# A change to a kernel

A Trainium2 kernel in raw Bass. Each change is traced through the code before it is run; then its result is given, and at the end why.

## The inputs

The reference program's inputs, by name, type and shape:

~~~text
L0_attn_x: float32 [4, 1024, 128]
L0_attn_c_attn_w: float32 [384, 128]
L0_attn_c_attn_b: float32 [384]
L0_attn_q2l_w: float32 [32, 8]
L0_attn_q2l_b: float32 [32]
L0_attn_kv2l_w: float32 [32, 8]
L0_attn_kv2l_b: float32 [32]
L0_attn_l2o_w: float32 [8, 32]
L0_attn_l2o_b: float32 [8]
L0_attn_wqk_w: float32 [32, 32]
L0_attn_wqk_b: float32 [32]
L0_attn_cproj_w: float32 [128, 128]
L0_attn_cproj_b: float32 [128]
L0_ffn_router_w: float32 [8, 128]
L0_ffn_w1: float32 [8, 128, 256]
L0_ffn_w2: float32 [8, 256, 128]
L0_c: float32 [4, 128]
L0_wmod: float32 [128, 768]
L1_attn_norm_w: float32 [128]
L1_attn_W1: float32 [128, 128]
L1_attn_W2: float32 [128, 128]
L1_attn_Wlast: float32 [128, 128]
L1_attn_conv_w: float32 [128, 3]
L1_attn_conv_b: float32 [128]
L1_attn_A: float32 [64]
L1_attn_Bw: float32 [64, 128]
L1_attn_Bb: float32 [64]
L1_attn_Cw: float32 [128, 64]
L1_attn_Cb: float32 [128]
L1_attn_Dw: float32 [128, 128]
L1_attn_Db: float32 [128]
L1_attn_dw: float32 [64, 128]
L1_attn_db: float32 [64]
L1_ffn_gate_weight: float32 [8, 128]
L1_ffn_W1: float32 [8, 128, 512]
L1_ffn_b1: float32 [8, 512]
L1_ffn_W2: float32 [8, 512, 128]
L1_ffn_b2: float32 [8, 128]
L1_ffn_Ws1: float32 [128, 512]
L1_ffn_bs1: float32 [512]
L1_ffn_Ws2: float32 [512, 128]
L1_ffn_bs2: float32 [128]
L1_c: float32 [4, 128]
L1_wmod: float32 [128, 768]
L2_attn_W_qkv: float32 [128, 3072]
L2_attn_W_out: float32 [1024, 128]
L2_ffn_W_fc: float32 [512, 128]
L2_ffn_W_proj: float32 [128, 512]
L2_c: float32 [4, 128]
L2_wmod: float32 [128, 768]
L3_attn_Wq: float32 [1024, 128]
L3_attn_Wk: float32 [256, 128]
L3_attn_Wv: float32 [256, 128]
L3_attn_Wo: float32 [128, 1024]
L3_ffn_weight: float32 [128, 128]
L3_ffn_aux_weight1: float32 [128, 128]
L3_ffn_aux_weight2: float32 [128, 128]
L3_ffn_bias: float32 [128]
L3_c: float32 [4, 128]
L3_wmod: float32 [128, 768]
~~~

## The kernel

This version passes the check below. Parts that the changes do not touch are left out, as marked.

~~~python
from contextlib import ExitStack
import numpy as np
import concourse.bass as bass
from concourse import mybir
F32, BF16, I32, U32, F32R = (mybir.dt.float32, mybir.dt.bfloat16, mybir.dt.int32, mybir.dt.uint32,
                             mybir.dt.float32r)
ALU, ACT, AX = mybir.AluOpType, mybir.ActivationFunctionType, mybir.AxisListType.X
ds = bass.ds
P = 128
B, T, C = 4, 1024, 128
NT = T // P
NTILES = B * NT
CHUNK = 512
NCH = T // CHUNK
# ... lines 15 to 19 left out
EXPERTS = 8
# ... lines 21 to 42 left out
def wait_apart(eng, sem, value):
    eng.wait_ge(sem, value)
    eng.sem_inc(APART["sem"], 1)
LN_SEMS = "ln_stats ln_aggr ln_eps ln_rstd ln_xn ln_tr hT_ready"
def open_ln(nc, ctx, t, tag):
    open_sb(nc, ctx, t, **{
        "ln_st" + tag: ([P, NT, 6], F32), "ln_mv" + tag: ([P, NT, 2], F32), "ln_ve" + tag: ([P, NT], F32),
        "ln_rs" + tag: ([P, NT], F32), "xn" + tag: ([P, NT, C], F32)})
    for n in ("ln_st", "ln_mv", "ln_ve", "ln_rs", "xn"):
# ... lines 52 to 63 left out
def ln_vector_scale(nc, dve, t, b):
    dve.wait_ge(t.ln_rstd, b + 1)
    for j in range(NT):
        nc.vector.tensor_scalar(t.xn[:, j, :], t.x[:, ds(b * NT + j, 1), :], t.ln_mv[:, j, 0:1],
# ... lines 68 to 73 left out
def ln_tensor_transpose(nc, pe, t, b):
    for j in range(NT):
        if j % 4 == 0:
            pe.wait_ge(t.ln_xn, b * NT + (j + 4))
        mm = nc.tensor.transpose(t.ps_t[j // 4][:, (j % 4) * P:(j % 4 + 1) * P], t.xn[:, j, :], t.ident[:, :])
        if j % 4 == 3:
            mm.then_inc(t.ln_tr, 1)
def ln_vector_modulate(nc, dve, t, b, layer, scale, shift, hT):
    for c in range(NCH):
        dve.wait_ge(t.ln_tr, b * NCH + (c + 1))
        nc.vector.tensor_scalar(hT[c], t.ps_t[c][:, :], t.modT[:, ds(b + (layer * 6 + scale) * B, 1)],
                                t.modT[:, ds(b + (layer * 6 + shift) * B, 1)], ALU.mult, ALU.add)\
            .then_inc(t.hT_ready, 1)
def setup(nc, t, dram, weights):
    with ExitStack() as ctx:
# ... lines 89 to 93 left out
        with nc.Block() as block:
# ... lines 95 to 105 left out
            def _(pool):
                nc.gpsimd.memset(t.minus_half[:, :], -0.5).then_inc(t.id_zero, 1)
                nc.gpsimd.memset(t.ones[:, :], 1.0).then_inc(t.id_zero, 1)
                for m in (t.ident, t.tri):
                    nc.gpsimd.memset(m[:, :], 0.0).then_inc(t.id_zero, 1)
                pool.wait_ge(t.id_zero, 4)
                nc.gpsimd.affine_select(out=t.ident[:, :], in_=t.ident[:, :], compare_op=ALU.not_equal, fill=1.0, base=0,
# ... lines 113 to 120 left out
            def _(pe):
                pe.wait_ge(t.sil_done, 1)
                pe.wait_ge(t.wmod_loaded, 16)
                for l in range(LAYERS):
                    for j in range(6):
                        at = (l * 6 + j) * B
                        mm = nc.tensor.matmul(t.ps_o[0][:, at:at + B], t.wmod[:, l, j * C:(j + 1) * C],
# ... lines 128 to 130 left out
                for n in range(LAYERS * B):
# ... lines 132 to 134 left out
                    ps = t.ps_t[n % 2]
                    for i, j in enumerate((GA, GB) + ((SA, CA) if l == 1 else ())):
# ... lines 137 to 140 left out
            def _(dve):
# ... lines 142 to 146 left out
                for l in range(LAYERS):
                    for j in range(6):
                        at = (l * 6 + j) * B
                        nc.vector.tensor_scalar(t.modT[:, at:at + B], t.ps_o[0][:, at:at + B],
                                                1.0 if j in (CA, CB) else 0.0, None, ALU.add).then_inc(t.mod_done, 1)
                for n in range(LAYERS * B):
                    l, b = n // B, n % B
                    ps = t.ps_t[n % 2]
# ... lines 155 to 166 left out
                            .then_inc(t.mod_done, 1)
                    dve.wait_ge(t.abs_done, n + 1)
                    nc.vector.scalar_tensor_tensor(out=t.gate_rows[:, n, :], in0=t.g_abs[:, :], scalar=0.25,
                                                   in1=t.g_sign[:, :], op0=ALU.max, op1=ALU.mult)\
                        .then_inc(t.rows_done, 1)
# ... lines 172 to 183 stand in the diff
    chunks_of = [[c for c, (j, _, _) in enumerate(chunks) if j == i] for i in range(NT)]
    NQ = len(chunks)
    turns = [(i, k, min(2, i + 1 - k)) for i in range(NT) for k in range(0, i + 1, 2)]
    turns_of = [[c for c, (j, _, _) in enumerate(turns) if j == i] for i in range(NT)]
# ... lines 188 to 193 stand in the diff
            "hT" + tag: ([P, T], F32), "wbuf" + tag: ([P, 3 * C], F32),
            "qT" + tag: ([P, 2, T], F32), "kT" + tag: ([P, 2, T], F32), "vv" + tag: ([P, 2, NT, C], F32),
            "sc" + tag: ([P, SLOTS, H, T], F32), "pT" + tag: ([P, 2, NT * H, 2 * P], F32),
            "oT" + tag: ([P, groups * T], F32), "mask" + tag: ([P, CHUNK], F32),
            "low" + tag: ([P, SLOTS * H], F32), "low0" + tag: ([P, SLOTS * H], F32),
            "rsum" + tag: ([P, SLOTS * H], F32), "rinv" + tag: ([P, SLOTS * H], F32),
            "att_out" + tag: ([P, C], F32), "table_in" + tag: ([P, 1], F32)})
        for n in "hT wbuf qT kT vv sc pT oT mask low low0 rsum rinv att_out table_in".split():
            t[n] = t[n + tag]
        open_sems(nc, ctx, t, f"att{layer}_", LN_SEMS + " w_here unit_done kq_read v_read table_here mask_zero mask_here "
# ... lines 204 to 211 stand in the diff
            else:
                pe.wait_ge(t.kq_read, KQ_READ[u])
        def units_at(n, s):
            return [(n, kind, c) for kind, c in UNITS_OF[n] if UNIT_AT[kind, c] == s]
        def last_unit(n):
# ... lines 217 to 222 stand in the diff
            return slice(h * D, (h + 1) * D)
        def over_batches(start, group, finish, eng):
            start()
            for b in range(B):
                next_b = b + 1 if b + 1 < B else None
                for g in range(groups):
                    group(b * groups + g, g, g % 2, g == 0, g == groups - 1, next_b if g >= groups - 2 else None)
                finish(b, next_b)
        with nc.Block() as block:
            @block.sync
            def _(sp):
                sp.sem_inc(t.unit_done, 1)
                for n in range(B * groups):
                    sp.wait_ge(t.unit_done, (MADE[last_unit(n - 1)] if n else 0) + 1)
                    sp.dma_start(t.wbuf[:, :], w_dram[n % groups, :, :]).then_inc(t.w_here, 16)
# ... lines 238 to 247 left out
            def _(pe):
                def unit(u, ps):
                    n, kind, c = u
                    if kind == "v":
                        for j in range(4):
                            mm = nc.tensor.matmul(ps[:, j * C:(j + 1) * C], t.hT[:, c * CHUNK + j * P:c * CHUNK + (j + 1) * P],
                                                  t.wbuf[:, 2 * C:3 * C], start=True, stop=True)
                    else:
                        w = 0 if kind == "q" else C
                        mm = nc.tensor.matmul(ps, t.wbuf[:, w:w + C], t.hT[:, c * CHUNK:(c + 1) * CHUNK],
                                              start=True, stop=True)
                    mm.then_inc(t.unit_done, 1)
                def unit_ahead(u, next_b):
                    n, kind, c = u
                    if (kind, c) == UNITS_OF[n][0]:
# ... lines 263 to 270 stand in the diff
                        await_unit_read(pe, (n, "q", i // 4))
                    pe.wait_ge(t.ev_done, n * (2 * NQ) + (2 * c - 2 + EV0))
                    for h in range(H):
                        mm = nc.tensor.matmul(SCORES[c % 2][h][:, 0:k1 - k0], t.qT[half(h), side, i * P:(i + 1) * P],
                                              t.kT[half(h), kv_side(n), k0:k1], start=True, stop=True)
                    mm.then_inc(t.qk_done, 1)
                def turn(n, c):
# ... lines 278 to 292 stand in the diff
                    for k in range(K):
                        q0 = 0 if k < K - 1 else P
                        for h in range(H):
                            mm = nc.tensor.matmul(VALUES[half(h), q0:2 * P], t.vv[:, kv_side(n), k, half(h)],
# ... lines 297 to 309 stand in the diff
                    wait_apart(pe, t.hT_ready, NCH)
                    pe.wait_ge(t.w_here, 16)
                    for k, (u, ps) in enumerate(first_units()):
                        if k >= 4:
                            await_unit_read(pe, ORDER[k - 4])
                        unit(u, ps)
                    for kind in "qv":
                        await_unit_read(pe, (0, kind, 1))
                    for i in range(3):
                        scores(0, chunks_of[i][0], 0)
                def group(n, g, side, first, last, next_b):
                    more = not last or next_b is not None
                    for s in range(NT):
                        tr = turns_of[s]
                        m, i = at(n, s + 3)
                        qk = chunks_of[i] if s + 3 < NT or more else []
# ... lines 326 to 333 stand in the diff
                            unit_ahead(u, next_b if last else None)
                        for c in tr[2:4]:
                            turn(n, c)
                        for c in qk:
                            scores(m, c, qk_side)
                        if s % 2 and s >= 3:
                            values(n, (s - 3) // 2)
                        elif s == 1 and not first:
                            values(n - 1, PAIRS - 1)
                def finish(b, next_b):
                    n = b * groups + (groups - 1)
# ... lines 345 to 352 stand in the diff
                        for q in range(groups):
                            mm = nc.tensor.matmul(t.ps_o[i % 2][:, 0:C], t.oT[:, q * T + i * P:q * T + (i + 1) * P],
                                                  t.w_out[layer][:, q, :], start=(q == 0), stop=(q == groups - 1))
                        mm.then_inc(t.out_done, 1)
                over_batches(start, group, finish, pe)
            @block.vector
            def _(dve):
                def evacuate(n, c):
                    i, k0, k1 = chunks[c]
                    wait_apart(dve, t.qk_done, n * NQ + (c + 1))
                    if k0:
                        wait_apart(dve, t.ev_done, n * (2 * NQ) + (2 * c + EV0))
# ... lines 365 to 384 left out
                def take_output(n, g, j):
                    dve.wait_ge(t.pv_done, n * PAIRS + (j + 1 + PV0))
                    nc.vector.tensor_copy(t.oT[:, ds(g * T + j * 2 * P, 2 * P)], VALUES[:, 0:2 * P]).then_inc(t.o_done, 1)
                def unit(u, ps):
                    n, kind, c = u
                    if kind == "v":
                        dve.wait_ge(t.unit_done, MADE[u] + 1)
                        nc.vector.tensor_copy(t.vv[:, kv_side(n), 4 * c:4 * c + 4, :], ps.rearrange("p (j c) -> p j c", c=C))\
# ... lines 393 to 399 stand in the diff
                def residual(b, i):
                    dve.wait_ge(t.out_done, b * NT + (i + 1))
                    nc.vector.tensor_tensor(t.att_out[:, :], t.ps_o[i % 2][:, 0:C], t.gate_rows[:, ds(b + layer * B, 1), 0:C],
                                            ALU.mult).then_inc(t.scaled_done, 1)
                    dve.wait_ge(t.scaled_done, b * NT + (i + 1 + SC0))
# ... lines 405 to 407 left out
                def start():
                    dve.sem_inc(t.ev_done, EV0)
                    dve.sem_inc(t.o_done, O0)
                    dve.sem_inc(t.pv_done, PV0)
                    dve.sem_inc(t.scaled_done, SC0)
                    ln_vector_normalise(nc, dve, t, 0)
                    ln_vector_modulate(nc, dve, t, 0, layer, CA, SA,
                                       [t.hT[:, c * CHUNK:(c + 1) * CHUNK] for c in range(NCH)])
                    for u, ps in first_units():
                        unit(u, ps)
# ... lines 418 to 421 left out
                def group(n, g, side, first, last, next_b):
                    more = not last or next_b is not None
                    for s in range(NT):
# ... lines 425 to 427 left out
                            row_scale(*at(n, s + 1))
                        if s % 2 == 0 and (s >= 4 or not first):
                            take_output(*((n, g, (s - 4) // 2) if s >= 4 else (n - 1, g - 1, (s + 4) // 2)))
                        if last and next_b is not None and s < 2:
                            norm_ahead(next_b, s)
# ... lines 433 to 439 stand in the diff
                            if s == 1:
                                ln_vector_stats(nc, t, next_b)
                            elif s == 2:
                                ln_vector_aggregate(nc, dve, t, next_b)
                            elif s == 4:
                                ln_vector_scale(nc, dve, t, next_b)
                def finish(b, next_b):
                    n = b * groups + (groups - 1)
                    take_output(n, groups - 1, PAIRS - 2)
                    take_output(n, groups - 1, PAIRS - 1)
# ... lines 450 to 453 left out
            def _(act):
                def exponential(n, i, h):
                    r, w = (i % SLOTS) * H + h, (i + 1) * P
                    act.wait_ge(t.ev_done, n * (2 * NQ) + (2 * chunks_of[i][-1] + h + 1 + EV0))
                    nc.scalar.activation(t.sc[:, i % SLOTS, h, 0:w], t.sc[:, i % SLOTS, h, 0:w], ACT.Exp,
                                         bias=t.low[:, r:r + 1], scale=-1.0, accum_out=t.rsum[:, r:r + 1])\
                        .then_inc(t.exp_done, 1)
                def copy(n, c):
                    i, k, m = turns[c]
# ... lines 463 to 469 stand in the diff
                    cols = slice(c * CHUNK, (c + 1) * CHUNK)
                    if kind != "v":
                        act.wait_ge(t.unit_done, MADE[u] + 1)
                    if kind == "q":
                        nc.scalar.mul(t.qT[:, n % 2, cols], ps, -D ** -0.5).then_inc(t.kq_read, 1)
# ... lines 475 to 481 stand in the diff
                    for i in range(2):
                        for h in range(H):
                            exponential(0, i, h)
                def group(n, g, side, first, last, next_b):
                    more = not last or next_b is not None
                    for s in range(NT):
                        tr = turns_of[s]
                        m, i = at(n, s + 2)
                        exp = s + 2 < NT or more
                        for c in tr[0:2]:
                            copy(n, c)
                        if exp:
                            exponential(m, i, 0)
                        for c in tr[2:4]:
                            copy(n, c)
# ... lines 497 to 503 stand in the diff
COMPOSING = "ca_w ca_b bd_q bd_kv bd_o rot qlb kvlb_col l2ob cprojT cpb_rows"
LQ, LRQ, LK, LRK, LV = range(5)
def compose_latent(nc, t):
    H = 4
    with ExitStack() as ctx:
        open_sb(nc, ctx, t, rep=([P, H + 1, P], F32))
        open_sems(nc, ctx, t, "lat_", "products_done rep_done bias_done rot_done sums_done const_ready")
        with nc.Block() as block:
            @block.vector
            def _(dve):
# ... lines 514 to 518 left out
                nc.vector.tensor_scalar(t.lat_b[:, 0:4], t.ps_o[0][:, 0:4], t.qlb[:, 0:1], None, ALU.add)\
                    .then_inc(t.bias_done, 1)
                nc.vector.tensor_scalar(t.lat_b[:, 4:12], t.ps_o[0][:, 4:12], t.kvlb_col[:, 0:1], None, ALU.add)\
                    .then_inc(t.bias_done, 1)
                nc.vector.tensor_copy(t.w_out[0][:, :, :], t.ps_t[0][:, :].rearrange("p (g c) -> p g c", c=C))\
# ... lines 524 to 527 left out
                for part, plain, turned in ((0, LQ, LRQ), (1, LK, LRK), (2, LV, None)):
# ... lines 529 to 531 left out
                    if turned is not None:
# ... lines 533 to 537 left out
                nc.vector.tensor_copy(t.lat_b[:, 12:20], t.ps_o[1][:, 0:8]).then_inc(t.const_ready, 1)
                nc.vector.tensor_tensor(t.out_b_rows[:, :], t.ps_t[1][:, 0:C], t.cpb_rows[:, :], ALU.add)\
                    .then_inc(t.const_ready, 1)
            @block.tensor
            def _(pe):
# ... lines 543 to 546 left out
                for part, bd in ((0, t.bd_q), (1, t.bd_kv), (2, t.bd_kv)):
                    for g in range(H):
                        nc.tensor.matmul(t.ps_o[0][:, part * H + g:part * H + g + 1], bd[:, g * P:(g + 1) * P],
                                         t.ca_b[:, part:part + 1], start=True, stop=True)
                for g in range(H):
                    mm = nc.tensor.matmul(t.ps_t[0][:, g * C:(g + 1) * C], t.bd_o[:, g * P:(g + 1) * P], t.cprojT[:, :],
# ... lines 553 to 556 left out
                nc.tensor.matmul(t.ps_o[1][:, 0:8], t.rot[:, :], t.lat_b[:, 0:8], start=True, stop=True)
                nc.tensor.matmul(t.ps_t[1][:, 0:C], t.rep[:, H, :], t.cprojT[:, :], start=True, stop=False)
                for g in range(H):
                    mm = nc.tensor.matmul(t.ps_t[1][:, 0:C], t.rep[:, g, :], t.w_out[0][:, g, :], start=False, stop=(g == H - 1))
                mm.then_inc(t.sums_done, 1)
def latent_attention(nc, t):
    H, D, G = 4, LATENT_DIM, 4
    UNITS = [(kind, c) for c in range(NCH) for kind in ("q", "rq", "k", "rk", "w", "v")]
    NU = len(UNITS)
    UNITS_AT = {s: (2 * s - 4, 2 * s - 3) for s in range(2, NT)}
# ... lines 567 to 570 left out
    chunks_of = [[c for c, (j, _, _) in enumerate(chunks) if j == i] for i in range(NT)]
    NQ = len(chunks)
    turns = [(i, k) for i in range(NT) for k in range(i + 1)]
    turns_of = [[c for c, (j, _) in enumerate(turns) if j == i] for i in range(NT)]
    NTC = len(turns)
    def at(n, i):
        return (n, i) if i < NT else (n + 1, i - NT)
    def split(s):
        tr = turns_of[s]
        cut = (len(tr) + 1) // 2
        return tr[:cut], UNITS_AT.get(s, ())[0:1], tr[cut:], UNITS_AT.get(s, ())[1:2]
    ring = []
    for s in range(NT):
        early, u0, late, u1 = split(s)
        ring += [("turn", c) for c in early] + [("unit", u) for u in u0] + [("turn", c) for c in late] + [("unit", u) for u in u1]
    place = {entry: k for k, entry in enumerate(ring)}
    assert len(ring) % 3 == 0
    with ExitStack() as ctx:
        open_ln(nc, ctx, t, tag)
        open_sb(nc, ctx, t, **{
            "hT" + tag: ([P, T], F32), "qT" + tag: ([P, 2, T], F32), "kT" + tag: ([P, 2, T], F32),
# ... lines 592 to 596 left out
        for n in "hT qT kT vv sc pT oT mask rope low low0 rsum rinv oR table_in".split():
            t[n] = t[n + tag]
        open_sems(nc, ctx, t, "att0_", LN_SEMS + " unit_done rope_read side_read rope_q rope_k table_here mask_zero mask_here "
                  "qk_done ev_done exp_done tr_done copied pv_done rinv_done spread_done oR_done o_done "
                  "out_done biased_done scaled_done x_done")
        SCORES = [t.ps_s[h // 2][:, (h % 2) * CHUNK:(h % 2 + 1) * CHUNK] for h in range(H)]
        RING, VALUES = (t.ps_t[0], t.ps_t[1], t.ps_o[1]), t.ps_o[0]
        EV0, CP0, PV0, OR0, OT0, SC0 = 4, 2, 1, 1, 2, 1
# ... lines 605 to 610 left out
        def await_unit_read(pe, n, u):
            kinds = ["wv".find(kind) >= 0 for kind, _ in UNITS[:u + 1]]
            if kinds[u]:
                pe.wait_ge(t.side_read, n * SIDE_UNITS + kinds.count(True))
            else:
                pe.wait_ge(t.rope_read, n * ROPE_UNITS + kinds.count(False))
        def bank_of(kind, c):
            return RING[place[kind, c] % 3]
        def await_bank(pe, n, kind, c, units):
            k, m = place[kind, c] - 3, n
            while k >= 0 and ring[k][0] == "unit" and not units:
                k -= 3
            if k < 0:
                k, m = k % 3 + len(ring) - 3, n - 1
            what, c = ring[k]
            if what == "unit":
                await_unit_read(pe, m + 1, c)
            else:
                pe.wait_ge(t.copied, n * NTC + (c + 1 + CP0 - (0 if m is n else NTC)))
# ... lines 630 to 636 left out
        with nc.Block() as block:
            @block.tensor
            def _(pe):
                def unit(n, g, u, ps):
                    kind, c = UNITS[u]
                    cols = slice(c * CHUNK, (c + 1) * CHUNK)
                    if kind == "v":
                        for j in range(4):
                            mm = nc.tensor.matmul(ps[:, j * C:(j + 1) * C], t.hT[:, c * CHUNK + j * P:c * CHUNK + (j + 1) * P],
                                                  t.w_lat[:, g, LV, :], start=True, stop=True)
                    elif kind == "w":
                        pe.wait_ge(t.rope_q, n * NCH + (c + 1))
                        mm = nc.tensor.matmul(ps, t.wqk_bd[:, :], t.rope[:, 0, :], start=True, stop=True)
                    else:
                        part = {"q": LQ, "rq": LRQ, "k": LK, "rk": LRK}[kind]
                        mm = nc.tensor.matmul(ps, t.w_lat[:, g, part, :], t.hT[:, cols], start=True, stop=True)
                    mm.then_inc(t.unit_done, 1)
                def unit_ahead(n, g, u, next_b):
                    if u == 0 and next_b is not None:
                        pe.wait_ge(t.hT_ready, next_b * NCH + NCH)
                    await_bank(pe, n, "unit", u, True)
                    unit(n + 1, g, u, bank_of("unit", u))
                def scores(n, c, side):
                    i, k0, k1 = chunks[c]
                    if k0 == 0 and i in (0, 4):
                        await_unit_read(pe, n, UNITS.index(("w", i // 4)))
                        pe.wait_ge(t.rope_k, n * NCH + (i // 4 + 1))
                    pe.wait_ge(t.ev_done, n * (H * NQ) + (H * c + EV0))
# ... lines 665 to 668 left out
                def turn(n, c, units):
                    i, k = turns[c]
                    if k == 0:
                        pe.wait_ge(t.exp_done, n * (NT * H) + H * (i + 1))
                    await_bank(pe, n, "turn", c, units)
                    for h in range(H):
                        mm = nc.tensor.transpose(bank_of("turn", c)[:, h * P:(h + 1) * P], row(i, h, k * P, (k + 1) * P),
                                                 t.ident[:, :])
                    mm.then_inc(t.tr_done, 1)
                def values(n, i, side, ahead=None):
                    pe.wait_ge(t.copied, n * NTC + (turns_of[i][-1] + 1 + CP0))
                    if i in (0, 4):
                        await_unit_read(pe, n, UNITS.index(("v", i // 4)))
                    pe.wait_ge(t.oR_done, n * NT + (i + OR0))
                    if ahead is not None:
                        pe.wait_ge(t.hT_ready, ahead)
                    for k in range(i + 1):
                        for h in range(H):
                            mm = nc.tensor.matmul(VALUES[quarter(h), 0:P], t.vv[:, side, k, quarter(h)],
# ... lines 688 to 690 left out
                    for h in range(H):
                        r = (i % 2) * H + h
                        mm = nc.tensor.matmul(VALUES[quarter(h), P:2 * P], t.rinv[:, r:r + 1].to_broadcast([P, D]),
                                              t.ident[:, :], start=True, stop=True)
                    mm.then_inc(t.spread_done, 1)
                def norm_ahead(n, b, c):
                    if c:
                        pe.wait_ge(t.hT_ready, b * NCH + c)
                    pe.wait_ge(t.oR_done, n * NT + (c + OR0))
                    pe.wait_ge(t.ln_xn, b * NT + 4 * (c + 1))
                    for j in range(4):
                        mm = nc.tensor.transpose(VALUES[:, j * P:(j + 1) * P], t.xn[:, 4 * c + j, :], t.ident[:, :])
                    mm.then_inc(t.ln_tr, 1)
                def start():
                    ln_tensor_transpose(nc, pe, t, 0)
                    wait_apart(pe, t.hT_ready, NCH)
                    for u in range(NU):
                        if u >= 4:
                            await_unit_read(pe, 0, u - 4)
                        unit(0, 0, u, SCORES[u % 4])
                    for u in range(NU - 4, NU):
                        await_unit_read(pe, 0, u)
                    scores(0, chunks_of[0][0], 0)
                    scores(0, chunks_of[1][0], 0)
                def group(n, g, side, first, last, next_b):
                    more = not last or next_b is not None
                    for s in range(NT):
# ... lines 718 to 725 left out
                        normed = last and next_b is not None
                        if s >= 1:
                            values(n, s - 1, side, next_b * NCH + s if normed and s < 3 else None)
                        elif not first:
                            values(n - 1, NT - 1, 1 - side)
                        if first and s == 0:
                            pe.wait_ge(t.scaled_done, n * 2 + SC0)
                        for c in early:
                            turn(n, c, more)
# ... lines 735 to 740 left out
                        for c in late:
                            turn(n, c, more)
                        for u in u1:
                            unit_ahead(n, (g + 1) % G, u, next_b if last else None)
                def finish(b, next_b):
# ... lines 746 to 750 left out
                    if next_b is not None:
                        await_unit_read(pe, n + 1, NU - 1)
                    else:
                        pe.wait_ge(t.copied, n * NTC + (NTC + CP0))
                    for i in range(NT):
                        if i >= 2:
                            pe.wait_ge(t.biased_done, b * NT + (i - 1))
                        for q in range(G):
                            mm = nc.tensor.matmul(t.ps_o[i % 2][:, 0:C], t.oT[:, q * T + i * P:q * T + (i + 1) * P],
# ... lines 760 to 763 left out
            def _(dve):
                def evacuate(n, c):
                    i, k0, k1 = chunks[c]
                    wait_apart(dve, t.qk_done, n * NQ + (c + 1))
                    if k0:
                        wait_apart(dve, t.ev_done, n * (H * NQ) + (H * c + EV0))
# ... lines 770 to 783 left out
                def take_output(n, i):
                    dve.wait_ge(t.spread_done, n * NT + (i + 1))
                    dve.wait_ge(t.o_done, n * NT + (i - 1 + OT0))
                    nc.vector.tensor_copy(t.oR[:, i % 2, :], VALUES[:, 0:2 * P]).then_inc(t.oR_done, 1)
                def unit(n, g, u, ps):
                    kind, c = UNITS[u]
                    if kind in "wv":
                        return
                    part = ("q", "rq", "k", "rk").index(kind)
                    b = (0, 12, 4, 16)[part] + g
                    table = (t.cos, t.sin)[part % 2]
                    dve.wait_ge(t.unit_done, n * NU + (u + 1))
                    if kind == "k":
                        dve.wait_ge(t.rope_k, n * NCH + c)
                    nc.vector.scalar_tensor_tensor(out=t.rope[:, part, :], in0=ps, scalar=t.lat_b[:, b:b + 1],
                                                   in1=table[:, c * CHUNK:(c + 1) * CHUNK], op0=ALU.add, op1=ALU.mult)\
                        .then_inc(t.rope_read, 1)
                def norm_ahead(b, c):
                    dve.wait_ge(t.ln_tr, b * NCH + (c + 1))
                    nc.vector.tensor_scalar(t.hT[:, c * CHUNK:(c + 1) * CHUNK], VALUES[:, :],
                                            t.modT[:, ds(b + CA * B, 1)], t.modT[:, ds(b + SA * B, 1)], ALU.mult, ALU.add)\
                        .then_inc(t.hT_ready, 1)
                def residual(b, i):
                    dve.wait_ge(t.out_done, b * NT + (i + 1))
                    nc.vector.tensor_tensor(t.xn[:, 0, :], t.ps_o[i % 2][:, 0:C], t.out_b_rows[:, :], ALU.add)\
                        .then_inc(t.biased_done, 1)
                    dve.wait_ge(t.biased_done, b * NT + (i + 1))
                    nc.vector.tensor_tensor(t.xn[:, 0, :], t.xn[:, 0, :], t.gate_rows[:, ds(b, 1), 0:C], ALU.mult)\
                        .then_inc(t.scaled_done, 1)
                    dve.wait_ge(t.scaled_done, b * NT + (i + 1 + SC0))
                    nc.vector.tensor_tensor(t.x[:, ds(b * NT + i, 1), :], t.x[:, ds(b * NT + i, 1), :],
                                            t.xn[:, 0, :].unsqueeze(1), ALU.add).then_inc(t.x_done, 1)
                    dve.wait_ge(t.x_done, b * NT + (i + 1))
                def start():
                    dve.wait_ge(t.x_loaded, 16)
                    dve.sem_inc(t.ev_done, EV0)
                    dve.sem_inc(t.pv_done, PV0)
                    dve.sem_inc(t.oR_done, OR0)
                    dve.sem_inc(t.o_done, OT0)
                    dve.sem_inc(t.scaled_done, SC0)
                    ln_vector_normalise(nc, dve, t, 0)
                    ln_vector_modulate(nc, dve, t, 0, 0, CA, SA, [t.hT[:, c * CHUNK:(c + 1) * CHUNK] for c in range(NCH)])
                    for u in range(NU):
                        unit(0, 0, u, SCORES[u % 4])
# ... lines 828 to 830 left out
                def group(n, g, side, first, last, next_b):
                    more = not last or next_b is not None
                    for s in range(NT):
                        m, i = at(n, s + 2)
                        qk = chunks_of[i] if s + 2 < NT or more else []
                        units = UNITS_AT.get(s, ()) if more else ()
                        done = (n, s - 1) if s >= 1 else (n - 1, NT - 1)
                        if s >= 1 or not first:
# ... lines 839 to 841 left out
                        if s >= 1 or not first:
                            take_output(*done)
                        if last and next_b is not None and s < 2:
                            norm_ahead(next_b, s)
                        for u in units[0:1]:
                            unit(n + 1, (g + 1) % G, u, bank_of("unit", u))
                        for c in qk[1:2]:
                            evacuate(m, c)
                        for u in units[1:2]:
                            unit(n + 1, (g + 1) % G, u, bank_of("unit", u))
                        if next_b is not None and not last:
                            if s == 1:
                                ln_vector_stats(nc, t, next_b)
                            elif s == 2:
                                ln_vector_aggregate(nc, dve, t, next_b)
                            elif s == 4:
# ... lines 858 to 866 left out
            def _(act):
                def exponential(n, i, h):
                    r, w = (i % 4) * H + h, (i + 1) * P
                    act.wait_ge(t.ev_done, n * (H * NQ) + (H * chunks_of[i][-1] + h + 1 + EV0))
# ... lines 871 to 873 left out
                def copy(n, c):
                    i, k = turns[c]
                    act.wait_ge(t.tr_done, n * NTC + (c + 1))
                    act.wait_ge(t.pv_done, n * NT + (i - 1 + PV0 + 0))
                    nc.scalar.copy(t.pT[:, k * H:(k + 1) * H, :],
                                   bank_of("turn", c).rearrange("p (j c) -> p j c", c=P)).then_inc(t.copied, 1)
                def unit(n, u, side, ps):
                    kind, c = UNITS[u]
                    if kind not in "wv":
                        return
                    act.wait_ge(t.unit_done, n * NU + (u + 1))
                    if kind == "w":
                        nc.scalar.activation(t.qT[:, side, c * CHUNK:(c + 1) * CHUNK], ps, ACT.Identity,
                                             bias=t.wqk_b[:, 0:1]).then_inc(t.side_read, 1)
                    else:
                        nc.scalar.copy(t.vv[:, side, 4 * c:4 * c + 4, :], ps.rearrange("p (j c) -> p j c", c=C))\
                            .then_inc(t.side_read, 1)
                def start():
                    act.sem_inc(t.copied, CP0)
                    nc.scalar.activation(t.table_in[:, :], t.minus_half[:, 0:1], ACT.Exp).then_inc(t.table_here, 1)
                    for u in range(NU):
                        unit(0, u, 0, SCORES[u % 4])
                    for h in range(H):
                        exponential(0, 0, h)
                def group(n, g, side, first, last, next_b):
                    more = not last or next_b is not None
                    for s in range(NT):
                        tr = turns_of[s]
                        cut = (len(tr) + 1) // 2
                        m, i = at(n, s + 1)
                        heads = range(H) if s + 1 < NT or more else ()
                        units = UNITS_AT.get(s, ()) if more else ()
                        for h in heads[0:1]:
                            exponential(m, i, h)
                        for c in tr[:cut]:
# ... lines 909 to 911 left out
                        for u in units[0:1]:
                            unit(n + 1, u, 1 - side, bank_of("unit", u))
                        for c in tr[cut:]:
# ... lines 915 to 917 left out
                        for u in units[1:2]:
                            unit(n + 1, u, 1 - side, bank_of("unit", u))
# ... lines 920 to 923 left out
            def _(pool):
                def unit(n, u, side):
                    kind, c = UNITS[u]
                    if kind == "rq":
                        pool.wait_ge(t.rope_read, n * ROPE_UNITS + (c * 4 + 2))
                        nc.gpsimd.tensor_tensor(t.rope[:, 0, :], t.rope[:, 0, :], t.rope[:, 1, :], ALU.add).then_inc(t.rope_q, 1)
                    elif kind == "rk":
                        pool.wait_ge(t.rope_read, n * ROPE_UNITS + (c * 4 + 4))
                        nc.gpsimd.tensor_tensor(t.kT[:, side, c * CHUNK:(c + 1) * CHUNK], t.rope[:, 2, :], t.rope[:, 3, :],
                                                ALU.add).then_inc(t.rope_k, 1)
# ... lines 934 to 938 left out
                def start():
# ... lines 940 to 945 left out
                    for u in range(NU):
                        unit(0, u, 0)
                def group(n, g, side, first, last, next_b):
                    more = not last or next_b is not None
                    for s in range(NT):
                        if s >= 1:
                            normalise(n, g, s - 1)
                        elif not first:
                            normalise(n - 1, g - 1, NT - 1)
                        for u in UNITS_AT.get(s, ()) if more else ():
                            unit(n + 1, u, 1 - side)
                        if next_b is not None and not last and s == 2:
# ... lines 958 to 961 left out
def experts_tensor(nc, pe, t, b, w1, w2, hT, nf, units, extra=None, between=None, follows=False):
    per_b = len(units)
    def hidden(u):
        c, e = units[u]
        for f in range(nf):
# ... lines 967 to 969 left out
            nc.tensor.matmul(t.ps_h[i % 4], w1(e, f), hT(c), start=True, stop=True).then_inc(t.h_done, 1)
    def product(u):
        c, e = units[u]
# ... lines 973 to 975 left out
        for j in range(4):
            more = extra is not None and e == 0
# ... lines 978 to 990 left out
def experts_scalar(nc, act, t, b, nf, units, func, bias, between=None, follows=False):
    per_b = len(units)
    for u, (c, e) in enumerate(units):
# ... lines 994 to 1001 left out
def experts_vector(nc, dve, t, b, units, weight, layer, ne, between=None):
    per_b = len(units)
    for u, (c, e) in enumerate(units):
        first, last = e == units[0][1], (u + 1 == per_b or units[u + 1][0] != c)
        dve.wait_ge(t.y_done, b * per_b + (u + 1))
        for j in range(4):
            src = t.ps_y[u % 2][:, j * C:(j + 1) * C]
            w = weight(b, c, j, e)
            if first:
                if w is None:
# ... lines 1012 to 1034 left out
def open_ffn(nc, ctx, t, layer, nf):
# ... lines 1036 to 1040 left out
    t["ps_y"] = t.ps_o
def moe_top2(nc, t):
    F, NF = 256, 2
    units = [(c, e) for c in range(NCH) for e in range(EXPERTS)]
    E8 = EXPERTS
    STEP = 8
    with ExitStack() as ctx:
# ... lines 1048 to 1052 left out
        with nc.Block() as block:
            @block.tensor
            def _(pe):
                def route(b):
                    pe.wait_ge(t.hT_ready, b * NCH + NCH)
                    for j in range(NT):
                        mm = nc.tensor.matmul(t.ps_t[0][:, j * E8:(j + 1) * E8], t.f0_hT[:, b % 2, j * P:(j + 1) * P],
# ... lines 1060 to 1150 left out
def gated_scan(nc, t):
    H, PAIRS = 64, B // 2
    with ExitStack() as ctx:
# ... lines 1154 to 1167 left out
        with nc.Block() as block:
            @block.scalar
            def _(act):
# ... lines 1171 to 1192 left out
                def take_turned(b):
                    for c in range(NCH):
# ... lines 1195 to 1198 left out
                        nc.scalar.copy(t.s_xnT[:, b % 2, 2 + c * CHUNK:2 + (c + 1) * CHUNK], t.ps_t[c]).then_inc(t.tev_done, 1)
# ... lines 1200 to 1298 left out
            def _(pe):
# ... lines 1300 to 1302 left out
                def turn(b):
# ... lines 1304 to 1490 left out
def moe_global(nc, t):
    F, NF = 512, 4
    NE = EXPERTS + 1
    units = [(c, e) for c in range(NCH) for e in range(NE)]
    E8 = EXPERTS
    BITS = 30
    with ExitStack() as ctx:
# ... lines 1498 to 1504 left out
        with nc.Block("gates") as block:
            @block.tensor
            def _(pe):
                await_loads(pe, t, "gwT")
                with pe.Fori(0, B) as b:
                    ln_tensor_transpose(nc, pe, t, b)
                    pe.wait_ge(t.hT_ready, b * NCH + NCH)
# ... lines 1512 to 1517 left out
                for i in range(BITS):
                    pe.wait_ge(t.v, 7 + 3 * i)
                    nc.tensor.matmul(t.ps_o[1][:, 0:2], t.ones[:, :], t.cnt[:, :], start=True, stop=True).then_inc(t.mm, 1)
# ... lines 1521 to 1535 left out
            def _(dve):
# ... lines 1537 to 1541 left out
                with dve.Fori(0, B) as b:
                    ln_vector_normalise(nc, dve, t, b)
                    ln_vector_modulate(nc, dve, t, b, 1, CB, SB, [t.hid[:, 0, c, :] for c in range(NCH)])
                    for c in range(NCH):
                        dve.wait_ge(t.hT_ready, b * NCH + (c + 1))
                        nc.vector.tensor_copy(t.g_hT[:, ds(b * T + c * CHUNK, CHUNK)], t.hid[:, 0, c, :]).then_inc(t.h_done, 1)
                    dve.wait_ge(t.lg_ps, b + 1)
                    nc.vector.tensor_copy(t.sc[:, ds(b * NT, NT), :],
                                          t.ps_o[0][:, 0:NT * E8].rearrange("p (j e) -> p j e", e=E8)).then_inc(t.lg_done, 1)
# ... lines 1551 to 1593 left out
                for k in range(NTILES // 4):
                    dve.wait_ge(t.gate_tr, k + 1)
                    nc.vector.tensor_copy(t.gateT[:, k * CHUNK:(k + 1) * CHUNK], t.ps_t[k % 2][0:NE, :]).then_inc(t.m1, 1)
# ... lines 1597 to 1630 left out
def ln_scalar_modulate(nc, act, t, b, layer, scale, shift, hT):
    for c in range(NCH):
        act.wait_ge(t.ln_tr, b * NCH + (c + 1))
        nc.scalar.activation(hT[c], t.ps_t[c][:, :], ACT.Identity, bias=t.modT[:, b + (layer * 6 + shift) * B:b + (layer * 6 + shift) * B + 1],
                             scale=t.modT[:, b + (layer * 6 + scale) * B:b + (layer * 6 + scale) * B + 1]).then_inc(t.hT_ready, 1)
def spiking_mlp(nc, t):
    NF = 4
    U = NCH * NF
    with ExitStack() as ctx:
# ... lines 1640 to 1643 left out
        with nc.Block() as block:
            @block.tensor
            def _(pe):
                def hidden(b, i):
                    c, f = i // NF, i % NF
                    if f == 0:
                        pe.wait_ge(t.hT_ready, b * NCH + (c + 1))
# ... lines 1651 to 1664 left out
                for b in range(B):
                    if b:
                        pe.wait_ge(t.hT_ready, b * NCH)
# ... lines 1668 to 1691 left out
            def _(dve):
                FIRES = SEQ_STEPS
                def first(b, c):
# ... lines 1695 to 1753 left out
def linear_chain(nc, t, out):
    with ExitStack() as ctx:
# ... lines 1756 to 1759 left out
        with nc.Block() as block:
# ... lines 1761 to 1768 left out
            def _(pe):
                await_loads(pe, t, "f3_w f3_a1 f3_a2 f3_bias")
                ps = t.ps_s[0]
                nc.tensor.transpose(ps[:, 0:C], t.f3_w[:, :], t.ident[:, :]).then_inc(t.weight_ps, 1)
# ... lines 1773 to 1775 left out
                nc.tensor.transpose(ps[:, 0:C], t.f3_m[:, 1, :], t.ident[:, :]).then_inc(t.weight_ps, 1)
# ... lines 1777 to 1779 left out
                for b in range(B):
                    if b:
                        pe.wait_ge(t.hT_ready, b * NCH)
                    ln_tensor_transpose(nc, pe, t, b)
                    for c in range(NCH):
                        pe.wait_ge(t.hT_ready, b * NCH + (c + 1))
# ... lines 1786 to 2023 left out
~~~

## The check

Each version is built for the chip and then run in the instruction-level simulator with its race detector on. The run must end, and the outputs must be finite and agree with the reference within bounds. A version can fail by a data race, a semaphore race, a deadlock, NaN or inf, wrong values, a read of memory that it has not written, or a refusal by the build. The simulator fills memory that was never written with NaN and refuses most reads of bytes that still belong to an earlier tile. The race detector takes semaphore waits and drains, with what follows from them, as order. Queue order serves between TensorE's matmuls and transposes, except in the row-tile case below; on another engine it does not order a compute instruction's write after an earlier compute instruction's read, whatever the distance. It also counts as data races, when nothing orders them, two engines on one PSUM bank and 32-partition quadrant, reads included; two matmuls from different row tiles of one tiling mode into one bank and quadrant; and two Pool instructions in which different Q7 cores both read or both write the same 16 partitions, the cores being counted from each operand's start partition. A wait on an engine's compute instruction covers its earlier compute instructions. Most reads of SBUF or PSUM bytes last written under another tensor's name are refused, padding included.

## Change 1, to the kernel above

~~~diff
--- before.py
+++ after.py
@@ -172,12 +172,6 @@
 def paired_attention(nc, t, layer, groups, w_dram, shared):
     H, D = 2, 64
     PAIRS = NT // 2
-    UNIT_AT = {("k", 0): 2, ("q", 0): 3, ("v", 0): 4, ("k", 1): 5, ("q", 1): 6, ("v", 1): 7}
-    UNITS_OF = [[unit for unit in UNIT_AT if n % shared == 0 or unit[0] == "q"] for n in range(B * groups)]
-    ORDER = [(n, kind, c) for n in range(B * groups) for kind, c in UNITS_OF[n]]
-    MADE = {u: k + 1 for k, u in enumerate(ORDER)}
-    KQ_READ = {u: k + 1 for k, u in enumerate([u for u in ORDER if u[1] != "v"])}
-    V_READ = {u: k + 1 for k, u in enumerate([u for u in ORDER if u[1] == "v"])}
     SLOTS = 4
     tag = f"_L{layer}"
     chunks = [(i, k, min((i + 1) * P, k + CHUNK)) for i in range(NT) for k in range(0, (i + 1) * P, CHUNK)]
@@ -188,6 +182,23 @@
     NTC = len(turns)
     def at(n, i):
         return (n, i) if i < NT else (n + 1, i - NT)
+    UNIT_AT = {("k", 0): 2, ("q", 0): 3, ("v", 0): 4, ("k", 1): 5, ("q", 1): 6, ("v", 1): 7}
+    UNITS_OF = [[unit for unit in UNIT_AT if n % shared == 0 or unit[0] == "q"] for n in range(B * groups)]
+    ORDER = [(n, kind, c) for n in range(B * groups) for kind, c in UNITS_OF[n]]
+    MADE = {u: k + 1 for k, u in enumerate(ORDER)}
+    KQ_READ = {u: k + 1 for k, u in enumerate([u for u in ORDER if u[1] != "v"])}
+    RING = []
+    for n in range(B * groups):
+        for s in range(NT):
+            tr = [(n, "turn", c) for c in range(len(turns)) if turns[c][0] == s]
+            if n % groups == groups - 1 and s < NCH and n + 1 < B * groups:
+                norm = [(n, "norm", s)]
+            else:
+                norm = []
+            units = [u for u in ORDER if u[0] == n + 1 and UNIT_AT[u[1:]] == s]
+            RING += tr[0:2] + norm + units + tr[2:4]
+    PLACE = {entry: k for k, entry in enumerate(RING)}
+    V_READ = {u: k + 1 for k, u in enumerate([u for u in ORDER if u[1] == "v"])}
     with ExitStack() as ctx:
         open_ln(nc, ctx, t, tag)
         open_sb(nc, ctx, t, **{
@@ -204,8 +215,8 @@
                   "qk_done ev_done exp_done tr_done copied pv_done rinv_done norm_done o_done "
                   "out_done scaled_done x_done")
         SCORES = [[t.ps_s[slot][:, h * CHUNK:(h + 1) * CHUNK] for h in range(H)] for slot in range(2)]
-        TURNED, VALUES, MISC = t.ps_t, t.ps_o[0], t.ps_o[1]
-        EV0, O0, CP0, PV0, SC0 = 4, 1, 2, 2, 1
+        BANKS, VALUES = (t.ps_t[0], t.ps_t[1], t.ps_o[1]), t.ps_o[0]
+        EV0, O0, PV0, SC0 = 4, 1, 2, 1
         def await_unit_read(pe, u):
             if u[1] == "v":
                 pe.wait_ge(t.v_read, V_READ[u])
@@ -217,6 +228,20 @@
             return (n,) + UNITS_OF[n][-1]
         def first_units():
             return [((0,) + u, SCORES[k // 2 % 2][k % 2]) for k, u in enumerate(UNITS_OF[0])]
+        def bank_of(entry):
+            return BANKS[PLACE[entry] % 3]
+        def await_bank(pe, entry):
+            k = PLACE[entry]
+            if bank_of(entry) is BANKS[2] and entry[0] % groups == 0 and entry[0]:
+                pe.wait_ge(t.scaled_done, entry[0] // groups * NT + SC0)
+            if k >= 3:
+                n, kind, c = RING[k - 3]
+                if kind == "turn":
+                    pe.wait_ge(t.copied, n * NTC + c + 1)
+                elif kind == "norm":
+                    pe.wait_ge(t.hT_ready, (n // groups + 1) * NCH + c + 1)
+                else:
+                    await_unit_read(pe, (n, kind, c))
         def kv_side(n):
             return n // shared % 2
         def half(h):
@@ -263,8 +288,8 @@
                         pe.wait_ge(t.w_here, n * 16 + 16)
                         if next_b is not None:
                             pe.wait_ge(t.hT_ready, next_b * NCH + NCH)
-                    await_unit_read(pe, ORDER[MADE[u] - 2])
-                    unit(u, MISC)
+                    await_bank(pe, u)
+                    unit(u, bank_of(u))
                 def scores(n, c, side):
                     i, k0, k1 = chunks[c]
                     if i in (0, 4) and k0 == 0:
@@ -278,15 +303,15 @@
                     i, k, m = turns[c]
                     if c == turns_of[i][0]:
                         pe.wait_ge(t.norm_done, n * (NT * H) + H * (i + 1))
-                    pe.wait_ge(t.copied, n * NTC + (c - 1 + CP0))
+                    await_bank(pe, (n, "turn", c))
                     for q in range(m):
                         for h in range(H):
-                            mm = nc.tensor.transpose(TURNED[c % 2][:, (q * H + h) * P:(q * H + h + 1) * P],
+                            mm = nc.tensor.transpose(bank_of((n, "turn", c))[:, (q * H + h) * P:(q * H + h + 1) * P],
                                                      t.sc[:, i % SLOTS, h, (k + q) * P:(k + q + 1) * P], t.ident[:, :])
                     mm.then_inc(t.tr_done, 1)
                 def values(n, j):
                     K = 2 * j + 2
-                    pe.wait_ge(t.copied, n * NTC + (turns_of[2 * j + 1][-1] + 1 + CP0))
+                    pe.wait_ge(t.copied, n * NTC + turns_of[2 * j + 1][-1] + 1)
                     if j in (0, 2):
                         await_unit_read(pe, (n - n % shared, "v", j // 2))
                     pe.wait_ge(t.o_done, n * PAIRS + (j + O0))
@@ -297,13 +322,10 @@
                                                   t.pT[:, j % 2, k * H + h, q0:2 * P], start=(k == 0), stop=(k == K - 1))
                     mm.then_inc(t.pv_done, 1)
                 def norm_ahead(n, b, c):
-                    if c:
-                        pe.wait_ge(t.hT_ready, b * NCH + c)
-                    else:
-                        await_unit_read(pe, last_unit(n))
+                    await_bank(pe, (n, "norm", c))
                     pe.wait_ge(t.ln_xn, b * NT + 4 * (c + 1))
                     for j in range(4):
-                        mm = nc.tensor.transpose(MISC[:, j * P:(j + 1) * P], t.xn[:, 4 * c + j, :], t.ident[:, :])
+                        mm = nc.tensor.transpose(bank_of((n, "norm", c))[:, j * P:(j + 1) * P], t.xn[:, 4 * c + j, :], t.ident[:, :])
                     mm.then_inc(t.ln_tr, 1)
                 def start():
                     ln_tensor_transpose(nc, pe, t, 0)
@@ -326,8 +348,6 @@
                         qk_side = side if s + 3 < NT else 1 - side
                         for c in tr[0:2]:
                             turn(n, c)
-                        if first and s == 2:
-                            pe.wait_ge(t.scaled_done, n + SC0)
                         if last and next_b is not None and s < 2:
                             norm_ahead(n, next_b, s)
                         for u in units_at(n + 1, s) if more else ():
@@ -345,8 +365,9 @@
                     values(n, PAIRS - 1)
                     await_loads(pe, t, f"w_out{layer}")
                     pe.wait_ge(t.o_done, n * PAIRS + (PAIRS + O0))
-                    if next_b is not None:
-                        await_unit_read(pe, last_unit(n + 1))
+                    for u in (last_unit(n + 1),) if next_b is not None else ():
+                        await_unit_read(pe, u)
+                    pe.wait_ge(t.copied, n * NTC + NTC)
                     for i in range(NT):
                         if i >= 2:
                             pe.wait_ge(t.scaled_done, b * NT + (i - 1 + SC0))
@@ -393,7 +414,7 @@
                             .then_inc(t.v_read, 1)
                 def norm_ahead(b, c):
                     dve.wait_ge(t.ln_tr, b * NCH + (c + 1))
-                    nc.vector.tensor_scalar(t.hT[:, c * CHUNK:(c + 1) * CHUNK], MISC[:, :],
+                    nc.vector.tensor_scalar(t.hT[:, c * CHUNK:(c + 1) * CHUNK], bank_of((b * groups - 1, "norm", c))[:, :],
                                             t.modT[:, ds(b + (layer * 6 + CA) * B, 1)],
                                             t.modT[:, ds(b + (layer * 6 + SA) * B, 1)], ALU.mult, ALU.add)\
                         .then_inc(t.hT_ready, 1)
@@ -433,7 +454,7 @@
                         for c in qk[0:1]:
                             evacuate(m, c)
                         for u in units_at(n + 1, s) if more else ():
-                            unit(u, MISC)
+                            unit(u, bank_of(u))
                         for c in qk[1:2]:
                             evacuate(m, c)
                         if next_b is not None and not last:
@@ -463,7 +484,7 @@
                     act.wait_ge(t.tr_done, n * NTC + (c + 1))
                     act.wait_ge(t.pv_done, n * PAIRS + (i // 2 - 1 + PV0))
                     nc.scalar.copy(t.pT[:, i // 2 % 2, k * H:(k + m) * H, (i % 2) * P:(i % 2 + 1) * P],
-                                   TURNED[c % 2][:, 0:m * H * P].rearrange("p (j c) -> p j c", c=P))\
+                                   bank_of((n, "turn", c))[:, 0:m * H * P].rearrange("p (j c) -> p j c", c=P))\
                         .then_inc(t.copied, 1)
                 def unit(u, ps):
                     n, kind, c = u
@@ -475,7 +496,6 @@
                     elif kind == "k":
                         nc.scalar.copy(t.kT[:, kv_side(n), cols], ps).then_inc(t.kq_read, 1)
                 def start():
-                    act.sem_inc(t.copied, CP0)
                     nc.scalar.activation(t.table_in[:, :], t.minus_half[:, 0:1], ACT.Exp).then_inc(t.table_here, 1)
                     for u, ps in first_units():
                         unit(u, ps)
@@ -497,7 +517,7 @@
                         if exp:
                             exponential(m, i, 1)
                         for u in units_at(n + 1, s) if more else ():
-                            unit(u, MISC)
+                            unit(u, bank_of(u))
                 def finish(b, next_b):
                     pass
                 over_batches(start, group, finish, act)
~~~

### Trace

1. Hunks in order.
 - Unit tables move below `at`. New `RING` lists every turn of all groups and every norm and unit issued ahead, and `PLACE` gives each entry its index.
 - `BANKS` becomes `(ps_t[0], ps_t[1], ps_o[1])`, while `VALUES` stays `ps_o[0]`. `CP0` goes.
 - New `bank_of` (index mod 3). New `await_bank` waits on `scaled_done`, `copied`, `hT_ready`, or the unit-read semaphores.
 - `unit_ahead` replaces its wait on the previous unit by `await_bank(pe, u)`.
 - `turn` replaces its `copied` wait by `await_bank`. `values` loses `CP0`.
 - PE `norm_ahead` replaces both bank waits by `await_bank`.
 - PE `group` loses `if first and s == 2: pe.wait_ge(t.scaled_done, n + SC0)`.
 - `finish` gains `pe.wait_ge(t.copied, n * NTC + NTC)`.
 - DVE `norm_ahead`, DVE `unit`, ACT `copy` and ACT `unit` take their bank from `bank_of`. ACT `start` loses `sem_inc(t.copied, CP0)`.

2. Does the ring order equal the PE issue order? `turns_of` has 1, 1, 2, 2, 3, 3, 4, 4 entries for s = 0..7, so NTC = 20. PE issues `tr[0:2]`, then norm, then units, then `tr[2:4]`. `RING += tr[0:2] + norm + units + tr[2:4]` gives the same order. `u[1:]` is `(kind, c)`, the key form of `UNIT_AT`. The norm condition `n % groups == groups - 1 and s < NCH and n + 1 < B * groups` equals `last and next_b is not None and s < 2`. The orders agree.

3. Are the `copied` counts right without `CP0`? ACT increments `copied` once per copy, in order of c, from 0. Turn (n, c) therefore ends at n*20 + c + 1, the value in `await_bank`. `values` waits for the last turn of row 2j+1 plus one, which fits. The first three entries (turns 0, 1, 2 of group 0) have k < 3 and do not wait. Banks 0 and 1 were last read by the modulate, which `wait_apart(pe, t.hT_ready, NCH)` in `start` covers. The first units use SCORES, so no unit of this call has touched bank 2 by then.

4. Can the distance-3 wait on ACT stall? ACT reads a k or q unit only after `tr[2:4]` and both exponentials of that step. At s = 5 the ring is t0, t1, k1, t2. Turn t2 waits for t0, and the next step's t0' waits for t1. The following t1' waits for k1, which ACT reads after copying t2 and after exponentials of row s+2. The scores of that row were issued at PE step s-1. No cycle arises here.

5. Can it stall on DVE? A v unit sits after `evacuate(m, c)` of `qk[0:1]`. PE issues `scores` at the end of step s, before any turn of step s+1 waits for v. The lines setting DVE's `qk` are left out. On the printed lines no cycle follows.

6. Is hT still safe when the first norm no longer waits for `last_unit(n)`? DVE writes hT only after `ln_tr`. That increment is on a transpose which PE issues after all earlier unit matmuls, and the Trainium skill's tensor-engine page says matmuls complete in program order. The write is therefore ordered. Norm c ends with `hT_ready` at (b+1)*NCH + c + 1, as the ring wait states.

7. Does `finish` cover bank 2 (`ps_o[1]`)? When `copied` reaches n*20 + 20, all turns are read and so, in ACT order, are the units it takes up to s = 6. `last_unit(n + 1)` covers the v unit at s = 7. This closes on the two waits in `finish`.

8. What does the moved `scaled_done` wait ask for? The line is `if bank_of(entry) is BANKS[2] and entry[0] % groups == 0 and entry[0]:` followed by `pe.wait_ge(t.scaled_done, entry[0] // groups * NT + SC0)`. For a turn, `entry[0]` is the running group, so turns of group n = groups wait for 1*8 + 1 = 9 after `finish(0)`. That is sound.
 For a unit, `entry[0]` is the group it is made for, not the group in which it is issued. `units_at(n + 1, s)` during n = groups - 1 yields entries with `entry[0] == groups`. Such a unit on bank 2 also waits for 9.

9. Who could raise `scaled_done` to 9 by then? Printed increments are `dve.sem_inc(t.scaled_done, SC0)`, giving 1, and one per `residual`. The wait for b*NT + (i+1+SC0) inside `residual` confirms one per row. `residual(0, i)` waits for `out_done` at i + 1, and PE increments that only in `finish(0)`. `over_batches` calls `finish(0, 1)` after `group(groups-1, ...)` returns. While units of group `groups` are being issued, the value is 1.

10. Does any such unit fall on bank 2? Offsets within group n = groups - 1, where `next_b` is 1: s0 turn 0, norm 1; s1 turn 2, norm 3; s2 turns 4, 5, k0 6; s3 turns 7, 8, q0 9; s4 turns 10, 11, v0 12, turn 13; s5 turns 14, 15, k1 16, turn 17; s6 turns 18, 19, q1 20, turns 21, 22; s7 turns 23, 24, v1 25, turns 26, 27.
 Residues mod 3 are k0 0, q0 0, v0 0, k1 1, q1 2, v1 1. All three residues occur. With group base ≡ 0, q1 is on bank 2; with base ≡ 1, k1 and v1; with base ≡ 2, k0, q0 and v0.
 The value of `groups` is left out, but no base escapes. The six-unit set requires `groups % shared == 0`, which a new batch needs because its K and V must be remade from the new hT.

11. Could another engine break the wait? PE stops at the wait inside `await_bank`. DVE then waits on a `unit_done`, `qk_done` or similar count that PE never makes, and never reaches `residual`. ACT stops on `tr_done` or `unit_done`. No other printed line increments `scaled_done`.

12. Is there an earlier failure in batch 0? Entries with `entry[0]` below `groups`, for groups > 1, skip the wait, since `entry[0] % groups` is nonzero or `entry[0]` is 0. Their banks are covered by steps 3 to 7. The new names are defined before the engine blocks, and the new operands are PSUM tiles of the same kind read by the same engines.

13. Weighing. The ring and its counts hold up. The certain fault is the `scaled_done` wait on look-ahead units of the next batch's first group: PE would wait for 9 with 1 present, ahead of the `finish` whose products let DVE supply the other eight. It is met on every schedule at the end of batch 0, with no race found before it. The forecast is a deadlock.

Verdict before the run: it deadlocks (chance of passing: 4 in 100).

### Result

The version deadlocked.

~~~text
DeadlockException: Deadlock detected!
simulate(): machine quiescent with 6 timeline(s) still parked — deadlock:
  Core 0: PE waits for DVE, DVE waits for PE.
  The program has branches, so an instruction said to be still to come may never run.
  Core 0: PE is stuck at I-21535 (EventSemaphore, just before kernel.py:282): att2_scaled_done (Sem153) is 1 and must be >= 9. DVE I-27953 (TensorTensor, kernel.py:423) would add 1, but comes 63 instructions after I-27874, where DVE is stuck; 31 more instructions would add to it.
  Core 0: DVE is stuck at I-27874 (EventSemaphore, just before kernel.py:390): att2_qk_done (Sem108) is 90 and must be >= 91. PE I-21539 (Matmult, kernel.py:299) would add 1, but comes 3 instructions after I-21535, where PE is stuck; 293 more instructions would add to it.
  Core 0: SP is stuck at I-19934 (DMACopy, kernel.py:262): att2_unit_done (Sem114) is 49 and must be >= 55. PE I-21536 (Matmult, kernel.py:282) would add 1, but comes 1 instruction after I-21535, where PE is stuck; 143 more instructions would add to it.
  Core 0: PL is stuck at I-19996 (EventSemaphore, just before kernel.py:71): att2_ln_aggr (Sem255) is 16 and must be >= 24. DVE I-28689 (BNStatsAggregate, kernel.py:63) would add 1, but comes 644 instructions after I-27874, where DVE is stuck; 15 more instructions would add to it.
  Core 0: ACT is stuck at I-31489 (TensorCopy, kernel.py:497): att2_unit_done (Sem114) is 49 and must be >= 50. PE I-21536 (Matmult, kernel.py:282) would add 1, but comes 1 instruction after I-21535, where PE is stuck; 143 more instructions would add to it.
~~~

## Trying a fix

Steps 8 to 10 found it. The message's PE line is their wait: `att2_scaled_done` is 1, must be 9. `att2_unit_done` 49 is 1 plus 48 units, so k0 of group 8 is stuck. A repair must key the wait to the running group; restricting it to turns and norms does.

~~~diff
--- before.py
+++ after.py
@@ -233,5 +233,5 @@
         def await_bank(pe, entry):
             k = PLACE[entry]
-            if bank_of(entry) is BANKS[2] and entry[0] % groups == 0 and entry[0]:
+            if entry[1] in ("turn", "norm") and bank_of(entry) is BANKS[2] and entry[0] % groups == 0 and entry[0]:
                 pe.wait_ge(t.scaled_done, entry[0] // groups * NT + SC0)
             if k >= 3:
~~~

Look-ahead units no longer wait for residuals that follow them. A new batch's first three ring entries are turns 0, 1 and 2, issued by s = 2, and one is on bank 2. Its wait for all eight residuals precedes later units on `ps_o[1]` and `values(n, 0)` on `ps_o[0]`, as the removed wait did. The risk is a fault beyond the first batch boundary that the deadlock hid; the ring counts traced there agree, so passing is likely. Chance of passing: 88 in 100.

The patched version passed the check.

The run confirms that the batch boundary is passed and that no second fault shows in the simulator; it was not run on a chip. The patch cures the cycle and keeps the ring of three banks. For a turn or a norm `entry[0]` is the running group; units get no such wait, and after a `finish` an earlier turn's wait covers them in PE queue order. Putting the removed line at `s == 2` back would avoid the cycle only if the wait in `await_bank` were taken out with it. That line stands after the turns of `tr[0:2]`, so it would not itself hold back turn 2, which falls on `ps_o[1]` here; this was not run.

## Why change 1 failed

A wait for increments that need the products of PE's `finish` may stand only on entries that PE issues after that `finish`. The rule comes from the code and the message. Before the change, `if first and s == 2` was keyed by the group being run, so it stood after `finish` and ahead of that group's units and `values(n, 0)`. A chip would hang too: the Trainium skill's page on debugging hangs names unsatisfiable semaphore waits as a cause (not run).

The trace in hindsight. The forecast was right. Step 8 decided it, seeing that a unit's `entry[0]` is "not the group in which it is issued"; step 9 showed that only `finish(0)` leads to the other eight increments. Step 10 left `groups` open and covered all three bases; the message fits 8, so the base is 7 × 26 = 182, residue 2, and its "k0, q0 and v0" is the case, k0 being met first. Step 11's open choice of counts settles as `qk_done` for DVE and `unit_done` for ACT. Step 5 rested on left-out DVE lines. The patched version's pass bears out the ring and its counts in the simulator.

To carry over. When a wait moves into a helper keyed by an entry, check whether the key names the group in which the entry is issued or the one it is made for; for work issued ahead, test the wait against increments that come only after the issuing group.
